# A change to a kernel

A Trainium2 kernel in raw Bass. Each change is traced through the code before it is run; then its result is given, and at the end why.

## The inputs

From the reference program:

~~~python
kernel_name = 'mk_adaln_d2_jaxref_r8_19e8a1'
~~~

The reference program's inputs, by name, type and shape:

~~~text
L0_attn_x: float32 [1, 2048, 128]
L0_attn_ln_w: float32 [4, 128]
L0_attn_ln_b: float32 [4, 128]
L0_attn_log_dt: float32 [4, 128]
L0_attn_A_re_log: float32 [4, 128, 32]
L0_attn_A_im: float32 [4, 128, 32]
L0_attn_C_re: float32 [4, 128, 32]
L0_attn_C_im: float32 [4, 128, 32]
L0_attn_D_skip: float32 [4, 128]
L0_attn_W_out: float32 [4, 256, 128]
L0_attn_b_out: float32 [4, 256]
L0_ffn_P_w: float32 [64, 128]
L0_ffn_U1: float32 [12, 64]
L0_ffn_U2: float32 [12, 64]
L0_ffn_U3: float32 [12, 64]
L0_ffn_W1: float32 [12, 512, 128]
L0_ffn_W2: float32 [12, 128, 512]
L0_ffn_b2: float32 [12, 128]
L0_c: float32 [1, 128]
L0_wmod: float32 [128, 768]
L1_attn_Wq: float32 [128, 128]
L1_attn_Wf: float32 [128, 128]
L1_attn_Wi: float32 [128, 128]
L1_attn_Wo: float32 [128, 128]
L1_ffn_wqkv: float32 [2, 128, 1536]
L1_ffn_q_scale: float32 [2, 64]
L1_ffn_k_scale: float32 [2, 64]
L1_ffn_wo: float32 [2, 512, 128]
L1_ffn_ln_g: float32 [2, 128]
L1_ffn_ln_b: float32 [2, 128]
L1_ffn_w1: float32 [2, 128, 682]
L1_ffn_b1: float32 [2, 682]
L1_ffn_w2: float32 [2, 341, 128]
L1_ffn_b2: float32 [2, 128]
L1_c: float32 [1, 128]
L1_wmod: float32 [128, 768]
~~~

## The kernel

This version passes the check below. Parts that the changes do not touch are left out, as marked.

~~~python
import math
from contextlib import ExitStack
import numpy as np
import concourse.bass as bass
from concourse import mybir
F32 = mybir.dt.float32
F32R = mybir.dt.float32r
ALU = mybir.AluOpType
ACT = mybir.ActivationFunctionType
AX = mybir.AxisListType
P = 128
N_TOK = 2048
TILES = N_TOK // P
BLOCKS = N_TOK // 512
EPS_LN = 1e-5
S4_LAYERS = 4
MODES = 32
GROUPS = P // MODES
HG = P // GROUPS
CHUNK = 64
CHUNKS = N_TOK // CHUNK
# ... lines 22 to 25 left out
PIECE = HG // PIECES
# ... lines 27 to 32 left out
DEPTH, HEADS, HEAD_DIM, WINDOW = 2, 8, 64, 64
# ... lines 34 to 55 left out
def exponents():
    near, far = CHUNK - 1 - np.arange(CHUNK), CHUNK * np.arange(CHUNKS)
# ... lines 58 to 69 left out
    def link(self, instruction):
        self.mark(instruction)
        self.wait()
# ... lines 73 to 80 left out
def program(nc, dram, out):
    ctx = ExitStack()
    with ctx:
        sems = {}
        def sem(name):
            if name not in sems:
                sems[name] = ctx.enter_context(nc.semaphore(name))
            return sems[name]
# ... lines 89 to 100 left out
        rest = ctx.enter_context(nc.sbuf_tensor("rest", [P, ARENA - KEPT - MAIN], F32))
# ... lines 102 to 105 left out
        bank = [psum[:, 512 * i:512 * (i + 1)] for i in range(8)]
# ... lines 107 to 112 left out
        def carve(at, *dims, parts=P):
            n = int(np.prod(dims))
            for start, end, tensor in stretches:
                if start <= at and at + n <= end:
                    return shaped(tensor[0:parts, at - start:at - start + n], dims)
            raise ValueError(f"{dims} at {at} is not within a stretch")
        top = [0]
        def keep(*dims, parts=P):
# ... lines 121 to 124 left out
            at = top[0]
            top[0] += n
            return carve(at, *dims, parts=parts)
        def keep_both(name, *dims):
            return keep(*dims), shaped(short[name][:, :], dims)
        xT = keep(N_TOK)
        hT = keep(N_TOK)
        ident = keep(P)
# ... lines 133 to 149 left out
        turn_mark = keep(2)
        warm = keep(1 + 3 * S4_LAYERS)
        top[0] = phase_base = KEPT
        zu = keep(P, CHUNKS)
# ... lines 154 to 161 stand in the diff
        expo = carve(at_back, HG * (CHUNK + CHUNKS))[CHUNK:P]
        dtaT = carve(at_back + HG * (CHUNK + CHUNKS), S4_LAYERS * P)[CHUNK:P]
        pow_re = [keep(HG, CHUNK) for _ in range(2)]
        pow_im = [keep(HG, CHUNK) for _ in range(2)]
# ... lines 166 to 171 stand in the diff
        glu_sig = states.rearrange("p a b c -> p (a b c)")
        k_rows = yT[:, 0:PIECE * CHUNK].rearrange("p (a b) -> p a b", a=PIECE)
        per_layer = S4_LAYERS * HG
        prm4 = carve(at_states, S4_LAYERS * 5, HG).rearrange("p (l i) h -> p l i h", l=S4_LAYERS)
        exps4, dta4 = (carve(at_states + i * per_layer, S4_LAYERS, 2, HG) for i in (5, 7))
        inverse4, square4, res_t, res_s = (carve(at_states + i * per_layer, S4_LAYERS, HG) for i in (9, 10, 11, 12))
        tanh4, r_chunk4, res_re, res_im = (keep(S4_LAYERS, HG) for _ in range(4))
# ... lines 179 to 184 left out
        weighted = keep(P)
        powers_of = keep(CHUNK + CHUNKS)
        mean_col = keep(1)
        sel_re = keep(HG, GROUPS)
# ... lines 189 to 195 stand in the diff
        g_im = keep(HG, CHUNKS)
        decay = keep(HG, CHUNKS)
        small = [keep(HG) for _ in range(14)]
        ones = keep(CHUNKS - 1)
        h_sq = [b_re.rearrange("p h c -> p (h c)")[:, 512 * i:512 * i + 512] for i in range(2)]
        z_rows = [(b_im, s_a)[i // 2].rearrange("p h c -> p (h c)")[:, 512 * (i % 2):512 * (i % 2) + 512].rearrange("p (t h) -> p t h", t=4)
                  for i in range(BLOCKS)]
        u_re, u_im = (glu_sig[:, i * HG * CHUNKS:(i + 1) * HG * CHUNKS].rearrange("p (h c) -> p h c", c=CHUNKS) for i in (0, 1))
# ... lines 204 to 213 left out
        y_part = [keep(512) for _ in range(2)]
# ... lines 215 to 260 left out
        kv = [keep(N_TOK) for _ in range(2)]
        state = [keep(N_TOK) for _ in range(2)]
        read = [keep(N_TOK) for _ in range(2)]
# ... lines 264 to 267 left out
        ff_norm = carve(at_heads, TILES, P)
# ... lines 269 to 288 left out
        def ln_pe_tokens(pe, src, written=None):
            for b in range(BLOCKS):
                if written is not None:
                    written(b)
                for t in range(4):
                    c = 4 * b + t
                    last = nc.tensor.transpose(bank[b][:, t * P:(t + 1) * P], src[:, c * P:(c + 1) * P], ident)
                last.then_inc(sem("ln_tokens"), 1)
        def ln_pe_back(pe, n, normed, first=4):
            for b in range(BLOCKS):
                pe.wait_ge(sem("ln_normed" if b < 2 else "ln_normed_late"), n * 2 + b % 2 + 1)
                for t in range(4):
                    c = 4 * b + t
                    last = nc.tensor.transpose(bank[first + b][:, t * P:(t + 1) * P], normed[:, c, :], ident)
                last.then_inc(sem("ln_back"), 1)
# ... lines 304 to 314 left out
        def ln_dve(dve, n, normed, dst, scale, bias, first=4):
            ln_dve_stats(dve, n)
            dve.wait_ge(sem("ln_rstd"), n * 2 + 1)
            for b in range(2):
                for t in range(4):
                    c = 4 * b + t
                    last = nc.vector.tensor_scalar(normed[:, c, :], bank[b][:, t * P:(t + 1) * P],
                                                   mean_var[:, c, 0:1], rstd[:, c:c + 1],
                                                   ALU.subtract, ALU.mult)
                last.then_inc(sem("ln_normed"), 1)
            for b in range(2):
                dve.wait_ge(sem("ln_back"), n * BLOCKS + b + 1)
                nc.vector.tensor_scalar(dst[:, 512 * b:512 * b + 512], bank[first + b][:, :], scale, bias,
                                        ALU.mult, ALU.add).then_inc(sem("ln_out_dve"), 1)
        def ln_dve_normed(dve, n, normed):
            for b in range(BLOCKS):
                dve.wait_ge(sem("ln_rstd"), n * 2 + b // 2 + 1)
                for t in range(4):
                    c = 4 * b + t
                    last = nc.vector.tensor_scalar(normed[:, c, :], bank[b][:, t * P:(t + 1) * P],
                                                   mean_var[:, c, 0:1], rstd[:, c:c + 1],
                                                   ALU.subtract, ALU.mult)
                last.then_inc(sem("ln_normed" if b < 2 else "ln_normed_late"), 1)
        def ln_dve_out(dve, n, dst, scale, bias):
            for b in range(BLOCKS):
                dve.wait_ge(sem("ln_back"), n * BLOCKS + b + 1)
                nc.vector.tensor_scalar(dst[:, 512 * b:512 * b + 512], bank[b][:, :], scale, bias,
                                        ALU.mult, ALU.add).then_inc(sem("ln_out_dve" if b < 2 else "ln_out_late"), 1)
        def ln_pool(pool, n):
            G_ = nc.gpsimd
            for half in range(2):
                tiles = slice(8 * half, 8 * half + 8)
                pool.wait_ge(sem("ln_aggr"), n * TILES + 8 * (half + 1))
                G_.tensor_tensor(var_eps[:, tiles], mean_var[:, tiles, 1], eps_col[:, tiles], ALU.add).then_inc(sem("ln_eps"), 1)
# ... lines 349 to 354 left out
        def ln_act(act, n, normed, dst, scale, bias, first=4):
# ... lines 356 to 362 left out
            for b in (2, 3):
                act.wait_ge(sem("ln_back"), n * BLOCKS + b + 1)
# ... lines 365 to 371 left out
        far_of = lambda first: psum[:, 512 * first:512 * first + FAR_COLS].rearrange("p (h c) -> p h c", c=CHUNKS)
        NEAR_COLS, FAR_COLS = HG * CHUNK, HG * CHUNKS
        CENTRED, SCORED = ((0, 1, 4, 5), (0, 1, 2, 3)), ((2, 3, 0, 1), (7, 5, 4, 6))
        BACKS = HG // 2
        EARLY = (BACKS, 10, 10, 10)
        def turned_back(N, q):
            late = N == 1 and q >= EARLY[1]
            return bank[(4, 5)[q % 2] if late else ((6, 7), (1, 0), (1, 3), (1, 3))[N][q % 2]]
# ... lines 380 to 408 stand in the diff
        def far_angles(G):
            return far_of(FAR_FIRST[G]) if G else outer_far
        def exponent_space(G):
            return outer_exp[G] if G < 2 else near(HIGH_BANKS)
        def s4_dve_near_turns(dve, G):
            dve.wait_ge(sem("s4_rounded"), ANGLE[f"near{G}"])
            nc.vector.scalar_tensor_tensor(turns, turns, MAGIC, near_angles(G),
                                           ALU.subtract, ALU.subtract).then_inc(sem("s4_turns"), 1)
        def s4_dve_far_turns(dve, G):
            dve.wait_ge(sem("s4_rounded"), ANGLE[f"far{G}"])
            nc.vector.scalar_tensor_tensor(far_turns, far_turns, MAGIC, far_angles(G), ALU.subtract, ALU.subtract).then_inc(sem("s4_turns"), 1)
        def s4_dve_powers(dve, G):
            V = nc.vector
            p_re, p_im, mag = pow_re[G % 2], pow_im[G % 2], exponent_space(G)
            dve.wait_ge(sem("s4_sin"), G * 2 + 2)
            dve.wait_ge(sem("s4_mag"), G + 1)
            if G:
                dve.wait_ge(sem("s4_sel"), G)
            V.tensor_copy(small[12], p_re[:, :, FIRST])
            V.tensor_copy(small[13], mag[:, :, FIRST]).then_inc(sem("s4_pow"), 1)
            dve.wait_ge(sem("s4_pow"), G * 3 + 1)
            V.tensor_tensor(p_im, p_im, mag, ALU.mult).then_inc(sem("s4_pow"), 1)
            V.scalar_tensor_tensor(p_re, p_re, 1.0, mag, ALU.subtract, ALU.mult, reverse0=True).then_inc(sem("s4_pow"), 1)
        def s4_dve_eps(dve, N, b):
            dve.wait_ge(sem("s4_var"), N * BLOCKS + b + 1)
            nc.vector.tensor_scalar(var_eps[:, 4 * b:4 * b + 4], bank[CENTRED[N > 0][b]][:, 0:4], EPS_LN, None, ALU.add).then_inc(sem("s4_var_eps"), 1)
        def s4_dve_z_rows(dve, N, b):
            dve.wait_ge(sem("s4_rstd"), N * BLOCKS + b + 1)
            dve.wait_ge(sem("s4_z_ps"), N * BLOCKS + b + 1)
            for t in range(4):
                c = 4 * b + t
                last = nc.vector.scalar_tensor_tensor(z_rows[b][:, t, :], bank[SCORED[N > 0][b]][:, t * P:(t + 1) * P],
                                                      rstd[:, c:c + 1], ln_wb[:, 1, :], ALU.mult, ALU.add)
            last.then_inc(sem("s4_z_rows"), 1)
        tokens = zu[0:CHUNK].rearrange("p h (t half) -> p half t h", half=2)
        def z_half(b, half):
            return tokens[:, half, 4 * b:4 * b + 4, :], z_rows[b][CHUNK * half:CHUNK * half + CHUNK]
        def s4_dve_z(dve, N, b):
            dve.wait_ge(sem("s4_z_rows"), N * 6 + b + 1)
# ... lines 448 to 460 stand in the diff
                dve.wait_ge(sem("s4_z_rows"), b + 1)
# ... lines 462 to 468 stand in the diff
            s4_dve_z_rows(dve, N, 0)
            s4_dve_eps(dve, N, 2)
            s4_dve_z_rows(dve, N, 1)
            s4_dve_eps(dve, N, 3)
# ... lines 473 to 476 left out
        def s4_dve_glu(dve, link, L, b):
# ... lines 478 to 480 left out
            sl = slice(512 * b, 512 * b + 512)
            link(V.scalar_tensor_tensor(glu_sig[:, sl], bank[GATED[b % 2]][:, :], b_out[:, 0:1],
                                        glu_sig[:, sl], ALU.add, ALU.mult))
            V.tensor_tensor(hT[:, sl], hT[:, sl], glu_sig[:, sl], ALU.add).then_inc(sem("s4_h"), 1)
# ... lines 485 to 495 stand in the diff
            V.tensor_tensor(b_re, in_re, phi_c, ALU.mult)
            V.tensor_tensor(s_a, in_im, phi_s, ALU.mult)
            V.tensor_tensor(b_im, in_im, phi_c, ALU.mult)
            link(V.tensor_tensor(s_b, in_re, phi_s, ALU.mult))
# ... lines 500 to 507 stand in the diff
            V.tensor_tensor_scan(flat(s_a), flat(decay), flat(b_re), 0.0, ALU.mult, ALU.add)
            link(V.tensor_tensor_scan(flat(s_b), flat(decay), flat(b_im), 0.0, ALU.mult, ALU.add))
            c1 = CHUNKS - 1
            sa_, sb_, gr, gi = (t[:, :, 0:c1] for t in (s_a, s_b, g_re, g_im))
            dve.wait_ge(sem("s4_phases"), L + 1)
            V.memset(u_re[:, :, 0], 0.0)
            V.memset(u_im[:, :, 0], 0.0)
            V.tensor_tensor(b_re[:, :, 0:c1], sa_, gr, ALU.mult)
            link(V.tensor_tensor(b_im[:, :, 0:c1], sb_, gi, ALU.mult))
            V.tensor_tensor(u_re[:, :, 1:CHUNKS], b_re[:, :, 0:c1], b_im[:, :, 0:c1], ALU.subtract).then_inc(sem("s4_u"), 1)
            V.tensor_tensor(sa_, sa_, gi, ALU.mult)
            link(V.tensor_tensor(sb_, sb_, gr, ALU.mult))
            V.scalar_tensor_tensor(u_im[:, :, 1:CHUNKS], sa_, -1.0, sb_, ALU.mult, ALU.subtract).then_inc(sem("s4_u"), 1)
            if L + 2 < S4_LAYERS:
                s4_dve_powers(dve, L + 2)
# ... lines 523 to 525 left out
            V.transpose(yT.rearrange("p (c i) -> p i c", i=CHUNK), y_act).then_inc(sem("s4_yT"), 1)
            if L + 3 < S4_LAYERS:
                s4_dve_near_turns(dve, L + 3)
# ... lines 529 to 534 left out
            else:
                for b in range(BLOCKS):
# ... lines 537 to 539 left out
                    V.scalar_tensor_tensor(xT[:, sl], hT[:, sl], gate[:, 2:3], xT[:, sl], ALU.mult, ALU.add).then_inc(sem("x_s4"), 1)
        def s4_pe_dta(pe, where):
            pe.wait_ge(sem("s4_dta"), 1)
            for G in range(S4_LAYERS):
                last = nc.tensor.transpose(bank[where][0:2 * HG, P * G:P * (G + 1)], dta4[:, G].rearrange("p a h -> p (a h)"), ident)
# ... lines 545 to 550 left out
        def s4_pe_far_angles(pe, G):
            for k in range(2):
                at = NEAR_COLS + 512 * k
                last = nc.tensor.matmul(bank[FAR_FIRST[G] + k][:, :], dtaT[HG:2 * HG, P * G:P * (G + 1)], expo[HG:2 * HG, at:at + 512], start=True, stop=True)
# ... lines 555 to 559 left out
        def s4_pe_kernel(pe, G):
            T = nc.tensor
            pe.wait_ge(sem("s4_sel"), G + 1)
            for hh in range(HG):
                q, at = hh // PIECE, CHUNK * (hh % PIECE)
                dst = bank[KERNEL[G]][32 * q:32 * q + GROUPS, at:at + CHUNK - 1]
                T.matmul(dst, sel_re[:, hh, :], pow_re[G % 2][:, hh, 1:CHUNK], start=True, stop=False)
                T.matmul(dst, sel_im[:, hh, :], pow_im[G % 2][:, hh, 1:CHUNK], start=False, stop=True)
            for q in range(PIECES):
                dst, hs = bank[KERNEL[G]][32 * q:32 * q + GROUPS, :].rearrange("p (h j) -> p h j", j=CHUNK)[:, :, CHUNK - 1], slice(PIECE * q, PIECE * (q + 1))
                T.matmul(dst, sel[:, 0, :], small[8][:, hs], start=True, stop=False)
                last = T.matmul(dst, ident[0:GROUPS, 0:GROUPS], skip[:, G, hs], start=False, stop=True)
            last.then_inc(sem("s4_k_ps"), 1)
        def s4_pe_back(pe, N, groups):
            for q in groups:
                if q >= 2:
                    pe.wait_ge(sem("s4_back"), N * BACKS + q - 1)
                for i in range(4):
                    last = nc.tensor.transpose(turned_back(N, q)[0:CHUNK, i * P:(i + 1) * P], (pow_re, pow_im)[i % 2][N % 2][:, 2 * q + i // 2, :], ident)
# ... lines 579 to 590 left out
        def s4_pe_z(pe, N, b):
# ... lines 592 to 595 left out
            if N == 0 and b >= 2:
                pe.wait_ge(sem("s4_var_eps"), b - 1)
# ... lines 598 to 605 left out
        def s4_pe_first_norm(pe):
# ... lines 607 to 615 left out
            pe.wait_ge(sem("s4_pow"), 3)
            s4_pe_back(pe, 0, range(4))
            s4_pe_var(pe, 0, 2)
            s4_pe_z(pe, 0, 2)
# ... lines 620 to 625 stand in the diff
                pe.wait_ge(sem("s4_sig"), L * BLOCKS + b)
            nc.tensor.matmul(bank[GATE][:, :], w_out[:, P:2 * P], rhs, start=True, stop=True).then_inc(sem("s4_gate_ps"), 1)
            if b == 1 and L + 2 < S4_LAYERS:
                pe.wait_ge(sem("s4_turns"), ANGLE[f"far{L + 2}"])
# ... lines 630 to 632 left out
        def s4_pe_layer(pe, L, more):
            T = nc.tensor
            pe.wait_ge(sem("s4_back"), (L + 1) * BACKS)
            for name, n in (("s4_z_rows", 6), ("s4_z_pool", 2), ("s4_z_second", 4)):
# ... lines 637 to 643 left out
            if L == 0:
# ... lines 645 to 648 left out
                pe.wait_ge(sem("s4_turns"), ANGLE["near2"])
                s4_pe_exponents(pe, 2)
                pe.wait_ge(sem("s4_k_rows"), 1)
                pe.wait_ge(sem("s4_pow"), 6)
                s4_pe_back(pe, 1, range(EARLY[1]))
                pe.wait_ge(sem("s4_turns"), ANGLE["far1"])
# ... lines 655 to 657 left out
            if L and more:
                pe.wait_ge(sem("s4_in"), L + 1)
                pe.wait_ge(sem("s4_pow"), (L + 2) * 3)
                s4_pe_kernel(pe, L + 1)
                s4_pe_back(pe, L + 1, range(EARLY[L + 1]))
            if L + 2 < S4_LAYERS:
                pe.wait_ge(sem("s4_pow"), (L + 3) * 3)
# ... lines 665 to 691 left out
            if more:
# ... lines 693 to 706 left out
                for _ in range(4):
# ... lines 708 to 710 left out
        def s4_act_rates(act):
# ... lines 712 to 714 left out
            act.wait_ge(sem("s4_dta"), 1)
# ... lines 716 to 720 left out
        def s4_act_round_near(act, G):
            if G < 2:
                act.wait_ge(sem("s4_outer"), OUTER[f"near{G}"])
            else:
                act.wait_ge(sem("s4_x_ps"), PRODUCT[f"near{G}"])
            if G:
                act.wait_ge(sem("s4_sin"), G * 2)
            nc.scalar.activation(turns, near_angles(G), ACT.Copy, bias=MAGIC).then_inc(sem("s4_rounded"), 1)
        def s4_act_sines_near(act, G):
            A = nc.scalar
            p_re, p_im = pow_re[G % 2], pow_im[G % 2]
            act.wait_ge(sem("s4_turns"), ANGLE[f"near{G}"])
# ... lines 733 to 738 left out
        def s4_act_round_far(act, G):
            if G == 0:
                act.wait_ge(sem("s4_outer"), OUTER["far0"])
            else:
                act.wait_ge(sem("s4_x_ps"), PRODUCT[f"far{G}"])
                act.wait_ge(sem("s4_sin_far"), G * 3)
                act.wait_ge(sem("s4_phases"), 1)
            nc.scalar.activation(far_turns, far_angles(G), ACT.Copy, bias=MAGIC).then_inc(sem("s4_rounded"), 1)
        def s4_act_sines_far(act, G):
            A = nc.scalar
            c, s_ = phi_re, phi_im
            act.wait_ge(sem("s4_turns"), ANGLE[f"far{G}"])
            if G:
                act.wait_ge(sem("s4_turned"), G)
                act.wait_ge(sem("s4_phases"), G)
            A.activation(s_, far_turns, ACT.Sin, scale=-TURN)
            A.activation(c, far_turns, ACT.Sin, scale=-TURN / 2).then_inc(sem("s4_sin_far"), 1)
# ... lines 756 to 759 left out
        def s4_act_magnitudes(act, G):
            if G < 2:
                act.wait_ge(sem("s4_outer"), OUTER[f"exp{G}"])
            else:
                act.wait_ge(sem("s4_x_ps"), PRODUCT[f"exp{G}"])
            where = exponent_space(G)
            nc.scalar.activation(where, where, ACT.Exp).then_inc(sem("s4_mag"), 1)
# ... lines 767 to 771 left out
        def s4_act_square(act, N, b):
            act.wait_ge(sem("s4_centred"), N * BLOCKS + b + 1)
            if N and b == 0:
                act.wait_ge(sem("s4_phases"), N + 1)
            nc.scalar.activation(h_sq[b % 2], bank[CENTRED[N > 0][b]][:, :], ACT.Square).then_inc(sem("s4_sq"), 1)
        def s4_act_z(act, N, b):
            act.wait_ge(sem("s4_z_rows"), N * 6 + b + 1)
            nc.scalar.activation(*z_half(b, 1), ACT.Copy).then_inc(sem("s4_z_second"), 1)
        def s4_act_k_rows(act, G):
            act.wait_ge(sem("s4_k_ps"), G + 1)
            if G:
                act.wait_ge(sem("s4_k_out"), G * 64)
            for q in range(PIECES):
                r = slice(32 * q, 32 * q + GROUPS)
                last = nc.scalar.activation(k_rows[r, :, :], bank[KERNEL[G]][r, :].rearrange("p (a b) -> p a b", a=PIECE), ACT.Copy)
            last.then_inc(sem("s4_k_rows"), 1)
        def s4_act_sigmoid(act, L, b):
            act.wait_ge(sem("s4_gate_ps"), L * BLOCKS + b + 1)
            nc.scalar.activation(glu_sig[:, 512 * b:512 * b + 512], bank[GATE][:, :],
                                 ACT.Sigmoid, bias=b_out[:, 1:2]).then_inc(sem("s4_sig"), 1)
        def s4_act_layer(act, L, more):
            A = nc.scalar
# ... lines 794 to 799 stand in the diff
                s4_act_sines_far(act, L + 1)
                if L == 0:
                    s4_act_magnitudes(act, 2)
                s4_act_back(act, L + 1, range(EARLY[L + 1]))
# ... lines 804 to 811 left out
            if L + 3 < S4_LAYERS:
                s4_act_round_near(act, L + 3)
            if ahead:
                s4_act_round_far(act, L + 2)
# ... lines 816 to 834 left out
        def s4_pool_decay(pool, G):
            if G:
                pool.wait_ge(sem("s4_u"), G * 2)
            nc.gpsimd.tensor_tensor(decay[:, :, 1:CHUNKS], r_chunk4[:, G].unsqueeze(2).to_broadcast([P, HG, CHUNKS - 1]),
                                    ones.unsqueeze(1).to_broadcast([P, HG, CHUNKS - 1]), ALU.mult).then_inc(sem("s4_decay"), 1)
        def s4_pool_outer(pool, where, G, part, powers):
            wide = [P, HG, powers.shape[-1]]
            nc.gpsimd.tensor_tensor(where, dta4[:, G, part, :].unsqueeze(2).to_broadcast(wide), powers.unsqueeze(1).to_broadcast(wide),
                                    ALU.mult).then_inc(sem("s4_outer"), 1)
# ... lines 844 to 848 left out
        def s4_pool_coefficients(pool, chain, G):
            TT = nc.gpsimd.tensor_tensor
            link = chain.link
            s1, s3, s4_, s5, s6, s7, cd_re, c2_im, c2_re, cd_im, sq, mag1 = small[1], small[3], small[4], small[5], small[6], small[7], small[8], small[9], small[10], small[11], small[12], small[13]
            s0, s2 = res_re[:, G], res_im[:, G]
            pool.wait_ge(sem("s4_pow"), (G + 1) * 3)
            if G:
# ... lines 856 to 862 stand in the diff
            link(nc.gpsimd.tensor_scalar(s1, mag1, 1.0, None, ALU.add))
            link(TT(s1, s1, tanh4[:, G], ALU.mult))
            link(TT(s3, sq, s1, ALU.mult))
            link(TT(s1, s1, s3, ALU.subtract))
            link(TT(s1, s1, sq, ALU.subtract))
            TT(s3, s0, s1, ALU.mult)
            TT(s4_, s2, e_im, ALU.mult)
            TT(s5, s0, e_im, ALU.mult)
            link(TT(s6, s2, s1, ALU.mult))
            TT(cd_re, s3, s4_, ALU.subtract)
            link(TT(cd_im, s5, s6, ALU.add))
            TT(s3, cd_re, w_re, ALU.mult)
            TT(s4_, cd_im, w_im, ALU.mult)
            TT(s5, cd_re, w_im, ALU.mult)
            link(TT(s6, cd_im, w_re, ALU.mult))
            TT(c2_re, s3, s4_, ALU.subtract)
            TT(c2_im, s5, s6, ALU.add).then_inc(sem("s4_coef"), 1)
            pool.wait_ge(sem("s4_coef"), G + 1)
            wide = [P, HG, GROUPS]
            TT(sel_re, sel[:, 0, :].unsqueeze(1).to_broadcast(wide), c2_re.unsqueeze(2).to_broadcast(wide), ALU.mult)
            TT(sel_im, sel[:, 1, :].unsqueeze(1).to_broadcast(wide), c2_im.unsqueeze(2).to_broadcast(wide), ALU.mult).then_inc(sem("s4_sel"), 1)
# ... lines 884 to 890 stand in the diff
            pool.wait_ge(sem("s4_sin_far"), G * 3 + 3)
            TT(g_re, phi_re, c2r, ALU.mult)
            TT(g_im, phi_re, c2i, ALU.mult)
            TT(g_x, phi_im, c2i, ALU.mult)
            chain.link(TT(g_y, phi_im, c2r, ALU.mult))
            TT(g_re, g_re, g_x, ALU.subtract)
            TT(g_im, g_im, g_y, ALU.add).then_inc(sem("s4_phases"), 1)
            pool.wait_ge(sem("s4_phases"), G + 1)
        def s4_pool_rstd(pool, N, b):
            tiles = slice(4 * b, 4 * b + 4)
            pool.wait_ge(sem("s4_var_eps"), N * BLOCKS + b + 1)
            nc.gpsimd.tensor_tensor(rstd[:, tiles], var_eps[:, tiles], neg_half[:, tiles], ALU.pow).then_inc(sem("s4_rstd"), 1)
        def s4_pool_norm(pool, N):
            for b in range(BLOCKS):
                s4_pool_rstd(pool, N, b)
            s4_pool_z(pool, N)
        def s4_pool_z(pool, N):
            for b in range(2):
                pool.wait_ge(sem("s4_z_rows"), N * 6 + b + 1)
                nc.gpsimd.tensor_copy(*z_half(b, 0)).then_inc(sem("s4_z_pool"), 1)
        def s4_pool_layer(pool, chain, L, more):
            if more:
                s4_pool_phases(pool, chain, L + 1)
                if L + 2 < S4_LAYERS:
                    s4_pool_coefficients(pool, chain, L + 2)
                s4_pool_decay(pool, L + 1)
                s4_pool_weighted(pool, L + 1)
                s4_pool_norm(pool, L + 1)
        def s4_sp_powers(sp, G, groups=range(GROUPS)):
            sp.wait_ge(sem("s4_pow"), (G + 1) * 3)
            for ri, src in ((0, pow_re[G % 2]), (1, pow_im[G % 2])):
                for g in groups:
                    at = CHUNK + MODES * ri
                    sp.dma_start(tp[at:at + MODES, HG * g:HG * (g + 1), :], src[32 * g:32 * g + 32]).then_inc(sem("s4_pow_moved"), 16)
# ... lines 925 to 931 left out
        def s4_sp_toeplitz(sp, G, groups=range(GROUPS)):
            sp.wait_ge(sem("s4_k_out"), (G + 1) * 64)
            for g in groups:
                src = bass.AP(tensor=k_pad.tensor, offset=g * HG * 2 * CHUNK, ap=[[1, CHUNK], [2 * CHUNK, HG], [1, CHUNK]])
                sp.dma_start(tp[0:CHUNK, HG * g:HG * (g + 1), :], src).then_inc(sem("s4_toep_in"), 16)
        def s4_sp_layer(sp, L):
# ... lines 938 to 940 left out
            if more:
                sp.wait_ge(sem("s4_z_rows"), one * 6)
                sp.dma_start(ln_wb, dram["ln_wb"][L + 1]).then_inc(sem("s4_ln_in"), 16)
            for ri, src in ((0, u_re), (1, u_im)):
                sp.wait_ge(sem("s4_u"), L * 2 + ri + 1)
                for g in range(GROUPS):
                    at = CHUNK + MODES * ri
                    sp.dma_start(zu[at:at + MODES, HG * g:HG * (g + 1), :], src[32 * g:32 * g + 32]).then_inc(sem("s4_u_moved"), 16)
            if more:
                s4_sp_k_out(sp, L + 1)
                sp.wait_ge(sem("s4_tp_free"), one)
                s4_sp_toeplitz(sp, L + 1)
                s4_sp_powers(sp, L + 1)
                sp.wait_ge(sem("s4_h"), one * BLOCKS)
        SPREAD = 4
        ROUTED = {name: n + 1 for n, name in enumerate([f"addr{b}" for b in range(BLOCKS)] + ["logit0", "logit1"] + [f"wT{b}" for b in range(BLOCKS)]
# ... lines 957 to 989 left out
        def moe_dve(dve, link):
# ... lines 991 to 1013 left out
            V.tensor_tensor(g3(logit), g3(logit), top8[:, :, 0:1].to_broadcast(wide), ALU.subtract).then_inc(sem("moe_shifted"), 1)
# ... lines 1015 to 1028 left out
        def moe_dve_blocks(dve, chain):
# ... lines 1030 to 1044 left out
            def low(b, e):
                dve.wait_ge(sem("moe_x_high"), b * EXPERTS + e + 1)
                V.tensor_tensor(x_low_s[:, e % AHEAD, :], x_low[:, e % AHEAD, :], x_high_s[:, e % AHEAD, :],
                                ALU.subtract).then_inc(sem("moe_x_low"), 1)
            def block_of_tokens(b, more):
# ... lines 1050 to 1055 left out
                for m in range(HID_CHUNKS):
                    dve.wait_ge(sem("moe_hid_high"), b * HID_CHUNKS + m + 1)
                    V.tensor_tensor(hid_low_s[:, m, :], hid_low[:, m, :], hid_high_s[:, m, :],
                                    ALU.subtract).then_inc(sem("moe_hid_low"), 1)
                dve.wait_ge(sem("moe_share_in2"), b * 16 + 16)
                for e in range(EXPERTS):
# ... lines 1062 to 1064 left out
                    if e:
                        dve.wait_ge(sem("moe_y_read"), b * EXPERTS + e + 3)
                        if e > 1:
                            chain.wait()
# ... lines 1069 to 1075 left out
                chain.wait()
# ... lines 1077 to 1079 left out
                V.scalar_tensor_tensor(xT[:, cols], y_acc, gate[:, 5:6], xT[:, cols],
                                       ALU.mult, ALU.add).then_inc(sem("moe_x"), 1)
# ... lines 1082 to 1169 left out
        def gla_dve(dve, link):
# ... lines 1171 to 1191 left out
            for v in range(LIN_DIM):
# ... lines 1193 to 1200 left out
                V.tensor_tensor_scan(state[i], keepT, kv[i], 0.0, ALU.mult, ALU.add).then_inc(sem("gla_state"), 1)
            for b in range(BLOCKS):
                dve.wait_ge(sem("gla_o_ps"), b + 1)
                sl = slice(512 * b, 512 * b + 512)
                V.scalar_tensor_tensor(xT[:, sl], bank[4 + b][:, :], gate[:, 8:9], xT[:, sl], ALU.mult, ALU.add).then_inc(sem("x_s4"), 1)
# ... lines 1206 to 1327 left out
        def ff_pool_layer(pool, chain, L):
            for c in range(TILES + 1):
                i = c % TURNED
                if c < TILES:
                    pool.wait_ge(sem("ff_rot"), L * 2 * TILES + 2 * c + 1)
                    nc.gpsimd.tensor_tensor(q_rot[:, i], q_rot[:, i], rot_tmp[:, 2 * (c % 2)], ALU.add).then_inc(sem("ff_q"), 1)
                if c:
                    pool.wait_ge(sem("ff_inv"), L * TILES + c)
                    chain.wait()
# ... lines 1337 to 1354 left out
            def scales(b):
                tiles = slice(4 * b, 4 * b + 4)
                pool.wait_ge(sem("ln_aggr"), (LN_FF + L) * TILES + 4 * b + 4)
                nc.gpsimd.tensor_tensor(var_eps[:, tiles], mean_var[:, tiles, 1], eps_col[:, tiles], ALU.add).then_inc(sem("ln_eps"), 1)
# ... lines 1359 to 1372 left out
        def ff_dve(dve, chain):
# ... lines 1374 to 1387 left out
            for L in range(DEPTH):
                dve.wait_ge(sem("ff_tables"), L + 1)
                for c in range(TILES + 1):
                    i = c % 2
                    for j, dst in ((0, q_rot), (1, k_rot)):
# ... lines 1393 to 1406 left out
                        if j == 1 and c:
                            dve.wait_ge(sem("ff_norm"), L * TILES + c)
                            V.reciprocal(inv_norm[:, c - 1], norms[:, c - 1]).then_inc(sem("ff_inv"), 1)
                    if c < TILES:
                        V.tensor_reduce(norms[:, c].rearrange("p j h -> p (j h)"),
                                        squares[:, 2 * i:2 * i + 2].rearrange("p j (h d) -> p (j h) d", h=HEADS),
                                        AX.X, ALU.add).then_inc(sem("ff_norm2"), 1)
# ... lines 1414 to 1425 left out
                def inverse_sums(c):
                    dve.wait_ge(sem("at_exp"), L * 2 * TILES + 2 * c + 2)
                    V.reciprocal(row_sum[:, c % 2], row_sum[:, c % 2]).then_inc(sem("at_inv"), 1)
                def attended(b):
                    dve.wait_ge(sem("at_wo_ps"), L * BLOCKS + b + 1)
                    sl = slice(512 * b, 512 * b + 512)
                    V.tensor_tensor(hT[:, sl], hT[:, sl], bank[7][:, :], ALU.add).then_inc(sem("at_h"), 1)
# ... lines 1433 to 1447 left out
                def normalised_out(b):
                    dve.wait_ge(sem("ln_back"), (LN_FF + L) * BLOCKS + b + 1)
                    V.tensor_scalar(nT[:, 512 * b:512 * b + 512], bank[NORM_BANKS[b]][:, :], cols[:, 7:8], cols[:, 8:9],
                                    ALU.mult, ALU.add).then_inc(sem("ln_out_dve"), 1)
                def gated(b, i):
                    size = FF_CHUNKS[i][1]
                    dve.wait_ge(sem("ff_gelu"), L * N_FF * BLOCKS + N_FF * b + i + 1)
                    V.scalar_tensor_tensor(ff_h[0:size, N_FF * (b % 2) + i, :], bank[FF_BANKS[i][0]][0:size, :], cols[0:size, i:i + 1],
                                           ff_g[0:size, i, :], ALU.add, ALU.mult).then_inc(sem("ff_act"), 1)
                def fed(b):
                    dve.wait_ge(sem("ff_y_ps"), L * BLOCKS + b + 1)
                    sl = slice(512 * b, 512 * b + 512)
                    V.scalar_tensor_tensor(hT[:, sl], bank[FED_BANKS[b % 2]][:, :], cols[:, 6:7], hT[:, sl], ALU.add, ALU.add).then_inc(sem("ff_x"), 1)
                    if L + 1 == DEPTH:
                        dve.wait_ge(sem("ff_x"), L * BLOCKS + b + 1)
                        V.scalar_tensor_tensor(xT[:, sl], hT[:, sl], gate[:, 11:12], xT[:, sl], ALU.mult, ALU.add).then_inc(sem("x_s4"), 1)
# ... lines 1464 to 1509 left out
        def ff_pe(pe):
# ... lines 1511 to 1514 left out
            for L in range(DEPTH):
# ... lines 1516 to 1543 left out
                def score(c):
# ... lines 1545 to 1550 left out
                    for m in range(HEADS // 2):
                        done = m == HEADS // 2 - 1
                        for w in range(2):
                            for r in range(2):
                                rows, at = slice(HEAD_DIM * r, HEAD_DIM * (r + 1)), m * P + (0 if w else first)
# ... lines 1556 to 1564 left out
                def values(c):
                    p = c % 2
                    for m in range(HEADS // 2):
                        for w, v in enumerate((v_mix[:, c % (2 * MIXED)], v_tok[:, c])):
                            for r in range(2):
                                at = HEAD_DIM * (2 * m + r)
                                last = T.matmul(bank[6][HEAD_DIM * r:HEAD_DIM * (r + 1), m * P + WINDOW * w:m * P + WINDOW * (w + 1)],
                                                v[:, at:at + HEAD_DIM], probsT[:, p, 4 * r + m, WINDOW * w:WINDOW * (w + 1)], start=True, stop=True)
                    last.then_inc(sem("at_o_ps"), 1)
                def tokens(b):
                    pe.wait_ge(sem("ff_s"), L * 2 * BLOCKS + BLOCKS + b + 1)
                    for t in range(4):
                        c = 4 * b + t
                        last = T.transpose(bank[NORM_BANKS[b]][:, t * P:(t + 1) * P], sT[:, c * P:(c + 1) * P], ident)
                    last.then_inc(sem("ln_tokens"), 1)
                def turned_back(b):
                    pe.wait_ge(sem("ln_normed"), OUT_OF_FF + L * BLOCKS + b + 1)
                    for t in range(4):
                        last = T.transpose(bank[NORM_BANKS[b]][:, t * P:(t + 1) * P], ff_tokens[:, b % 2, t, :], ident)
                    last.then_inc(sem("ln_back"), 1)
                def normed(b):
                    pe.wait_ge(sem("ln_out_dve"), OUT_OF_FF + L * BLOCKS + b + 1)
                def both(b, i):
                    (at, size), (a_bank, g_bank) = FF_CHUNKS[i], FF_BANKS[i]
# ... lines 1589 to 1592 left out
                    T.matmul(bank[g_bank][0:size, :], wf1_sb[:, FF + at:FF + at + size], rhs, start=True, stop=True)
                    T.matmul(bank[a_bank][0:size, :], wf1_sb[:, at:at + size], rhs,
                             start=True, stop=True).then_inc(sem("ff_ag_ps"), 1)
                def feed(b):
# ... lines 1597 to 1601 left out
                    for i, (at, size) in enumerate(FF_CHUNKS):
# ... lines 1603 to 1611 left out
                for c in range(TILES + 1):
# ... lines 1613 to 1616 left out
                    if c < TILES:
                        for r in range(2):
                            pe.wait_ge(sem("at_P"), L * 2 * TILES + 2 * c + r + 1)
                            for m in range(HEADS // 2):
                                last = T.transpose(bank[4 + r][:, m * P:(m + 1) * P], probs[:, c % 2, 4 * r + m, :], ident)
# ... lines 1622 to 1655 left out
        def _(sp):
            sp.dma_start(prm4, dram["prm"].rearrange("l p i h -> p l i h")).then_inc(sem("s4_prm_in"), 16)
            sp.dma_start(ident, dram["ident"]).then_inc(sem("consts_in"), 16)
            sp.dma_start(xT, dram["xT"]).then_inc(sem("x_in"), 16)
            sp.dma_start(cond, dram["cond"]).then_inc(sem("consts_in"), 16)
            sp.dma_start(wmod_sb, dram["wmod"]).then_inc(sem("expo_in"), 16)
            sp.dma_start(sel, dram["sel"]).then_inc(sem("expo_in"), 16)
            sp.dma_start(skip, dram["skip"].rearrange("l g h -> g l h")).then_inc(sem("expo_in"), 16)
            sp.dma_start(ln_wb, dram["ln_wb"][0]).then_inc(sem("s4_ln_in"), 16)
            sp.dma_start(expo, dram["expo"].rearrange("o (r e) -> (o r) e", r=2 * HG)).then_inc(sem("expo_in"), 16)
# ... lines 1666 to 1680 stand in the diff
            for dst, name in ((pw_sb, "pw"), (u_sb, "u"), (b2_sb, "b2")):
                sp.dma_start(dst, dram[name]).then_inc(sem("late_in"), 16)
            sp.dma_start(w1_low, dram["w1"]).then_inc(sem("moe_w1_in"), 16)
            sp.dma_start(w2_low, dram["w2"]).then_inc(sem("moe_w2_in"), 16)
# ... lines 1685 to 1730 left out
        def _(pool):
# ... lines 1732 to 1734 left out
            chain = Chain(pool, sem("p_chain"))
            chain.link(nc.gpsimd.memset(neg_half, -0.5))
            pool.wait_ge(sem("zero_set"), 4)
            pool.wait_ge(sem("s4_dta"), 1)
            near_powers, far_powers = powers_of[:, 0:CHUNK], powers_of[:, CHUNK:CHUNK + CHUNKS]
            s4_pool_outer(pool, outer_near[0], 0, 1, near_powers)
            s4_pool_outer(pool, outer_exp[0], 0, 0, near_powers)
# ... lines 1742 to 1753 stand in the diff
            for L in range(S4_LAYERS):
                s4_pool_layer(pool, chain, L, more=L < S4_LAYERS - 1)
            ln_pool(pool, LN_B)
            for w_high_s, w_low, w_low_s, n in ((w1_high_s, w1_low, w1_low_s, "1"), (w2_high_s, w2_low, w2_low_s, "2")):
                if n == "2":
                    pool.wait_ge(sem("moe_weight"), 1)
                for e in range(EXPERTS):
                    pool.wait_ge(sem(f"moe_w{n}_high"), e + 1)
                    nc.gpsimd.tensor_tensor(w_low_s[:, e], w_low[:, e], w_high_s[:, e], ALU.subtract).then_inc(sem(f"moe_w{n}_low"), 1)
# ... lines 1763 to 1771 left out
            for L in range(DEPTH):
                ff_pool_layer(pool, chain, L)
# ... lines 1774 to 1776 left out
        def _(act):
            s4_act_rates(act)
            act.wait_ge(sem("consts_in"), 32)
            nc.scalar.activation(cond_sig, cond, ACT.Sigmoid).then_inc(sem("cond"), 1)
            s4_act_dtaT(act, 6)
            s4_act_round_near(act, 0)
# ... lines 1783 to 1792 stand in the diff
            s4_act_back(act, 0, range(BACKS))
# ... lines 1794 to 1800 stand in the diff
            gla_act(act)
            ff_act(act)
            for b in range(BLOCKS):
                act.wait_ge(sem("result_ps"), b + 1)
                nc.scalar.activation(ff_norm[:, 4 * b:4 * b + 4, :], bank[RESULT_BANKS[b]][:, :].rearrange("p (a b) -> p a b", a=4), ACT.Copy).then_inc(sem("result"), 1)
        @block.vector
        def _(dve):
            chain = Chain(dve, sem("v_chain"))
            link = chain.link
            V = nc.vector
            V.memset(s_b[:, 0:2, :], 0.0).then_inc(sem("zero_set"), 1)
            V.memset(decay, 0.0).then_inc(sem("zero_set"), 1)
            V.memset(warm, 0.5)
            counted = far_turns.rearrange("p h c -> p (h c)")[:, 0:2 * CHUNK]
            link(V.memset(counted[:, 0:CHUNK], 1.0))
            link(V.tensor_tensor_scan(counted[:, CHUNK:2 * CHUNK], counted[:, 0:CHUNK], counted[:, 0:CHUNK], -1.0, ALU.mult, ALU.add))
            V.tensor_scalar(powers_of[:, 0:CHUNK], counted[:, CHUNK:2 * CHUNK], -1.0, float(CHUNK - 1), ALU.mult, ALU.add).then_inc(sem("zero_set"), 1)
            V.tensor_scalar(powers_of[:, CHUNK:CHUNK + CHUNKS], counted[:, CHUNK:CHUNK + CHUNKS], float(CHUNK), None, ALU.mult).then_inc(sem("zero_set"), 1)
# ... lines 1819 to 1823 left out
            V.tensor_scalar(centre, ident, 1.0 / P, None, ALU.subtract)
            ln_dve_stats(dve, LN_A)
            s4_dve_near_turns(dve, 0)
# ... lines 1827 to 1829 left out
            V.tensor_scalar(one_plus, bank[7][:, 0:12], 1.0, None, ALU.add).then_inc(sem("cond"), 1)
# ... lines 1831 to 1838 left out
            V.scalar_tensor_tensor(gate, mod_sign, -1.0, mod_abs, ALU.add, ALU.mult)
            for L in range(S4_LAYERS):
                s4_dve_layer(dve, chain, L, more=L < S4_LAYERS - 1)
            moe_dve(dve, link)
            moe_dve_blocks(dve, chain)
            gla_dve(dve, link)
            ff_dve(dve, chain)
        @block.tensor
        def _(pe):
            T = nc.tensor
            pe.wait_ge(sem("consts_in"), 32)
            def busy(n):
                for _ in range(n):
                    T.matmul(bank[5][:, :], ident, xT[:, 0:512], start=True, stop=True)
            s4_pe_dta(pe, 6)
            pe.wait_ge(sem("x_in"), 16)
            ln_pe_tokens(pe, xT)
# ... lines 1856 to 1870 left out
            for b in range(BLOCKS):
                pe.wait_ge(sem("x_s4"), 2 * BLOCKS + b + 1)
                for t in range(4):
                    last = T.transpose(bank[RESULT_BANKS[b]][:, t * P:(t + 1) * P], xT[:, (4 * b + t) * P:(4 * b + t + 1) * P], ident)
                last.then_inc(sem("result_ps"), 1)
def kernel(**inputs):
# ... lines 1877 to 1885 left out
    laid = {
        "ident": np.eye(P, dtype=np.float32),
        "cond": np.stack([arr("L0_c").reshape(P), arr("L1_c").reshape(P)], axis=1),
        "wmod": np.stack([arr("L0_wmod"), arr("L1_wmod")], axis=1),
        "xT": arr("L0_attn_x").reshape(N_TOK, P).T,
# ... lines 1891 to 1905 left out
    for i, (at, size) in enumerate(FF_CHUNKS):
# ... lines 1907 to 1910 left out
    for i, (at, size) in enumerate(FF_CHUNKS):
# ... lines 1912 to 1942 left out
~~~

## The check

Each version is built for the chip and then run in the instruction-level simulator with its race detector on. The run must end, and the outputs must be finite and agree with the reference within bounds. A version can fail by a data race, a semaphore race, a deadlock, NaN or inf, wrong values, a read of memory that it has not written, or a refusal by the build. The simulator fills memory that was never written with NaN and refuses most reads of bytes that still belong to an earlier tile. The race detector takes semaphore waits and drains, with what follows from them, as order. Queue order serves between TensorE's matmuls and transposes, except in the row-tile case below; on another engine it does not order a compute instruction's write after an earlier compute instruction's read, whatever the distance. It also counts as data races, when nothing orders them, two engines on one PSUM bank and 32-partition quadrant, reads included; two matmuls from different row tiles of one tiling mode into one bank and quadrant; and two Pool instructions in which different Q7 cores both read or both write the same 16 partitions, the cores being counted from each operand's start partition. A wait on an engine's compute instruction covers its earlier compute instructions. Most reads of SBUF or PSUM bytes last written under another tensor's name are refused, padding included.

## Change 1, to the kernel above

~~~diff
--- before.py
+++ after.py
@@ -154,8 +154,6 @@
         tp = keep(P, CHUNK)
         wmod_sb = tp.rearrange("p a b -> p (a b)")[:, 0:2 * 768].rearrange("p (a b) -> p a b", a=2)
         at_zu, at_tp = phase_base, phase_base + P * CHUNKS
-        outer_near = [carve(at, HG, CHUNK) for at in (at_zu, at_tp + 2 * HG * CHUNK)]
-        outer_exp = [carve(at, HG, CHUNK) for at in (at_zu + HG * CHUNK, at_tp + 3 * HG * CHUNK)]
         outer_far = carve(at_tp + HG * CHUNK, HG, CHUNKS)
         at_back = top[0]
         back = keep(HG, 2, P, parts=CHUNK)
@@ -166,6 +164,8 @@
         b_re, b_im, s_a, s_b = (keep(HG, CHUNKS) for _ in range(4))
         z_tok = keep(TILES, P)
         yT = z_tok.rearrange("p a b -> p (a b)")
+        outer_near = [carve(at_zu, HG, CHUNK), pow_re[1]]
+        outer_exp = [carve(at_zu + HG * CHUNK, HG, CHUNK), yT.rearrange("p (h j) -> p h j", j=CHUNK)]
         at_states = top[0]
         states = keep(HG, 2, CHUNKS)
         y_act = states.rearrange("p a b c -> p (a b c)").rearrange("p (i h) -> p i h", h=HG)
@@ -189,7 +189,6 @@
         sel_im = keep(HG, GROUPS)
         turns = keep(HG, CHUNK)
         far_turns = keep(HG, CHUNKS)
-        first_g_x = yT[:, HG * CHUNKS:2 * HG * CHUNKS].rearrange("p (h c) -> p h c", c=CHUNKS)
         phi_re = keep(HG, CHUNKS)
         phi_im = keep(HG, CHUNKS)
         g_re = keep(HG, CHUNKS)
@@ -380,29 +379,35 @@
         GATED, GATE, KERNEL = (4, 6), 5, (0, 2, 0, 0)
         NEAR_FIRST, FAR_FIRST = (4, 4, 4, 0), (0, 2, 6, 6)
         PRODUCT = {name: n + 1 for n, name in enumerate(("near2", "far1", "exp2", "near3", "far2", "exp3", "far3"))}
-        OUTER = {name: n + 1 for n, name in enumerate(("near0", "exp0", "far0", "exp1", "near1"))}
+        OUTER = {name: n + 1 for n, name in enumerate(("near0", "exp0", "far0", "near1", "exp1"))}
         ANGLE = {name: n + 1 for n, name in enumerate(("near0", "far0", "near1", "near2", "far1", "near3", "far2", "far3"))}
         def s4_dve_rates(dve, link):
             V = nc.vector
             dve.wait_ge(sem("s4_rates"), 1)
             V.scalar_tensor_tensor(dta4[:, :, 0, :], exps4[:, :, 1, :], -1.0, exps4[:, :, 0, :], ALU.mult, ALU.mult)
             V.scalar_tensor_tensor(dta4[:, :, 1, :], prm4[:, :, 2, :], 1.0 / (2 * math.pi), exps4[:, :, 0, :], ALU.mult, ALU.mult).then_inc(sem("s4_dta"), 1)
-        def s4_dve_residues(dve, link):
+        def s4_dve_inverse(dve, link):
             V = nc.vector
             V.tensor_tensor(square4, exps4[:, :, 1, :], exps4[:, :, 1, :], ALU.mult)
             link(V.tensor_tensor(inverse4, prm4[:, :, 2, :], prm4[:, :, 2, :], ALU.mult))
             link(V.scalar_tensor_tensor(inverse4, square4, 1.0, inverse4, ALU.mult, ALU.add))
-            link(V.reciprocal(inverse4, inverse4))
+            V.reciprocal(inverse4, inverse4).then_inc(sem("s4_dta"), 1)
+        def s4_pool_residues(pool, chain):
+            TT = nc.gpsimd.tensor_tensor
+            link = chain.link
             a_im, c_re, c_im = (prm4[:, :, i, :] for i in (2, 3, 4))
             e_are = exps4[:, :, 1, :]
-            V.tensor_tensor(res_re, c_im, a_im, ALU.mult)
-            V.tensor_tensor(res_t, c_re, e_are, ALU.mult)
-            V.tensor_tensor(res_im, c_re, a_im, ALU.mult)
-            link(V.tensor_tensor(res_s, c_im, e_are, ALU.mult))
-            V.tensor_tensor(res_re, res_re, res_t, ALU.subtract)
-            link(V.tensor_tensor(res_im, res_im, res_s, ALU.add))
-            V.scalar_tensor_tensor(res_re, res_re, 2.0, inverse4, ALU.mult, ALU.mult)
-            V.scalar_tensor_tensor(res_im, res_im, -2.0, inverse4, ALU.mult, ALU.mult).then_inc(sem("s4_dta"), 1)
+            TT(res_re, c_im, a_im, ALU.mult)
+            TT(res_t, c_re, e_are, ALU.mult)
+            TT(res_im, c_re, a_im, ALU.mult)
+            link(TT(res_s, c_im, e_are, ALU.mult))
+            TT(res_re, res_re, res_t, ALU.subtract)
+            link(TT(res_im, res_im, res_s, ALU.add))
+            pool.wait_ge(sem("s4_dta"), 2)
+            TT(res_re, res_re, inverse4, ALU.mult)
+            link(TT(res_im, res_im, inverse4, ALU.mult))
+            nc.gpsimd.tensor_scalar(res_re, res_re, 2.0, None, ALU.mult)
+            link(nc.gpsimd.tensor_scalar(res_im, res_im, -2.0, None, ALU.mult))
         def near_angles(G):
             first = NEAR_FIRST[G]
             return outer_near[G] if G < 2 else near(psum[:, 512 * first:512 * first + NEAR_COLS])
@@ -448,13 +453,14 @@
             nc.vector.tensor_copy(*z_half(b, 0)).then_inc(sem("s4_z_rows"), 1)
         def s4_dve_first_norm(dve, link):
             s4_dve_eps(dve, 0, 0)
+            s4_dve_inverse(dve, link)
             s4_dve_eps(dve, 0, 1)
             s4_dve_powers(dve, 0)
             s4_dve_z_rows(dve, 0, 0)
             s4_dve_z_rows(dve, 0, 1)
+            s4_dve_near_turns(dve, 1)
             s4_dve_eps(dve, 0, 2)
             s4_dve_eps(dve, 0, 3)
-            s4_dve_residues(dve, link)
             s4_dve_z_rows(dve, 0, 2)
             s4_dve_z_rows(dve, 0, 3)
             for b in range(BLOCKS):
@@ -462,7 +468,6 @@
                 nc.vector.tensor_copy(*z_half(b, 1)).then_inc(sem("s4_z_second"), 1)
             for b in (2, 3):
                 s4_dve_z(dve, 0, b)
-            s4_dve_near_turns(dve, 1)
         def s4_dve_norm(dve, N):
             s4_dve_eps(dve, N, 0)
             s4_dve_eps(dve, N, 1)
@@ -485,11 +490,17 @@
         def s4_dve_layer(dve, chain, L, more):
             V = nc.vector
             link = chain.link
+            if L == 0:
+                dve.wait_ge(sem("s4_coef"), 1)
             for k in range(PIECES):
                 dve.wait_ge(sem("s4_in_ps"), L * PIECES + k + 1)
                 last = V.transpose(glu_sig[:, 512 * k:512 * k + 512], bank[k][:, :])
             last.then_inc(sem("s4_in"), 1)
             dve.wait_ge(sem("s4_in"), L + 1)
+            if L == 0:
+                s4_dve_powers(dve, 1)
+                s4_dve_near_turns(dve, 2)
+                dve.wait_ge(sem("s4_phases"), 1)
             dve.wait_ge(sem("s4_sin_far"), L * 3 + 3)
             phi_c, phi_s = phi_re, phi_im
             in_re, in_im = states[:, :, 0, :], states[:, :, 1, :]
@@ -500,8 +511,6 @@
             V.tensor_tensor(b_re, b_re, s_a, ALU.add).then_inc(sem("s4_turned"), 1)
             link(V.tensor_tensor(b_im, b_im, s_b, ALU.subtract))
             if L == 0:
-                s4_dve_near_turns(dve, 2)
-                s4_dve_powers(dve, 1)
                 s4_dve_far_turns(dve, 1)
             flat = lambda t: t.rearrange("p h c -> p (h c)")
             dve.wait_ge(sem("s4_decay"), L + 1)
@@ -620,6 +629,9 @@
             s4_pe_var(pe, 0, 3)
             s4_pe_z(pe, 0, 3)
             s4_pe_back(pe, 0, range(4, BACKS))
+            pe.wait_ge(sem("s4_var_eps"), BLOCKS)
+            for _ in range(2):
+                nc.tensor.matmul(bank[5][:, :], ident, xT[:, 0:512], start=True, stop=True)
         def s4_pe_glu(pe, L, b):
             rhs = yT[:, 512 * b:512 * b + 512]
             if b:
@@ -794,6 +806,8 @@
             ahead = L + 2 < S4_LAYERS
             if ahead:
                 s4_act_sines_near(act, L + 2)
+            if L == 0:
+                s4_act_round_far(act, 1)
             if L and ahead:
                 s4_act_magnitudes(act, L + 2)
             if more:
@@ -856,7 +870,6 @@
                 pool.wait_ge(sem("s4_k_ps"), G)
             else:
                 pool.wait_ge(sem("s4_rates"), 2)
-                pool.wait_ge(sem("s4_dta"), 2)
             p_re, p_im = pow_re[G % 2], pow_im[G % 2]
             e_im = p_im[:, :, FIRST]
             w_re, w_im = p_re[:, :, FIRST], p_im[:, :, FIRST]
@@ -884,7 +897,7 @@
         def s4_pool_phases(pool, chain, G):
             TT = nc.gpsimd.tensor_tensor
             cc = [P, HG, CHUNKS]
-            g_x, g_y = (s_b, b_re) if G else (first_g_x, far_turns)
+            g_x, g_y = (s_b, b_re) if G else (s_b, far_turns)
             c2r, c2i = small[10].unsqueeze(2).to_broadcast(cc), small[9].unsqueeze(2).to_broadcast(cc)
             if G:
                 pool.wait_ge(sem("s4_u"), G * 2)
@@ -1666,15 +1679,10 @@
             sp.wait_ge(sem("zero_set"), 1)
             sp.dma_start(k_pad[:, CHUNK:2 * CHUNK], s_b.rearrange("p h c -> p (h c)")[:, 0:CHUNK]).then_inc(sem("to_dram"), 16)
             sp.wait_ge(sem("s4_turns"), ANGLE["far0"])
-            s4_sp_powers(sp, 0, (0, 1))
-            sp.wait_ge(sem("s4_turns"), ANGLE["near1"])
-            s4_sp_powers(sp, 0, (2,))
+            s4_sp_powers(sp, 0)
             s4_sp_k_out(sp, 0)
             sp.wait_ge(sem("to_dram"), 16)
-            s4_sp_toeplitz(sp, 0, (0, 1, 2))
-            sp.wait_ge(sem("s4_pow"), 6)
-            s4_sp_powers(sp, 0, (3,))
-            s4_sp_toeplitz(sp, 0, (3,))
+            s4_sp_toeplitz(sp, 0)
             for L in range(S4_LAYERS):
                 s4_sp_layer(sp, L)
             sp.wait_ge(sem("x_s4"), BLOCKS)
@@ -1742,12 +1750,17 @@
             s4_pool_outer(pool, outer_far, 0, 1, far_powers)
             ln_pool(pool, LN_A)
             s4_pool_weighted(pool, 0)
+            s4_pool_outer(pool, outer_near[1], 1, 1, near_powers)
+            pool.wait_ge(sem("ln_back"), BLOCKS)
             s4_pool_outer(pool, outer_exp[1], 1, 0, near_powers)
-            s4_pool_outer(pool, outer_near[1], 1, 1, near_powers)
-            s4_pool_norm(pool, 0)
+            s4_pool_rstd(pool, 0, 0)
+            s4_pool_rstd(pool, 0, 1)
+            s4_pool_residues(pool, chain)
             pool.wait_ge(sem("expo_in"), 64)
             s4_pool_coefficients(pool, chain, 0)
-            pool.wait_ge(sem("s4_z_rows"), 6)
+            s4_pool_rstd(pool, 0, 2)
+            s4_pool_rstd(pool, 0, 3)
+            s4_pool_z(pool, 0)
             s4_pool_phases(pool, chain, 0)
             s4_pool_decay(pool, 0)
             s4_pool_coefficients(pool, chain, 1)
@@ -1783,10 +1796,10 @@
             s4_act_magnitudes(act, 0)
             s4_act_round_far(act, 0)
             s4_act_sines_near(act, 0)
-            s4_act_magnitudes(act, 1)
+            s4_act_round_near(act, 1)
             s4_act_square(act, 0, 0)
             s4_act_square(act, 0, 1)
-            s4_act_round_near(act, 1)
+            s4_act_magnitudes(act, 1)
             s4_act_sines_far(act, 0)
             s4_act_square(act, 0, 2)
             s4_act_square(act, 0, 3)
@@ -1794,7 +1807,6 @@
             s4_act_sines_near(act, 1)
             s4_act_round_near(act, 2)
             s4_act_k_rows(act, 0)
-            s4_act_round_far(act, 1)
             for L in range(S4_LAYERS):
                 s4_act_layer(act, L, more=L < S4_LAYERS - 1)
             moe_act(act)
~~~

### Trace

1. Hunks in order.
- `outer_near[1]` moves from tp to `pow_re[1]`, and `outer_exp[1]` from tp to all of yT. `first_g_x` goes.
- OUTER swaps near1 and exp1.
- The residues split: the inverse stays on DVE, the rest moves to Pool.
- `s4_dve_first_norm`: the inverse comes after eps 0, and near turns 1 come earlier.
- `s4_dve_layer`, L=0: adds waits on `s4_coef` 1 and `s4_phases` 1. `s4_dve_powers(dve, 1)` and near turns 2 run right after `s4_in`.
- PE gains two filler matmuls into bank 5.
- ACT: `s4_act_round_far(act, 1)` moves into layer 0; round_near(1) and magnitudes(1) trade places.
- Pool coefficients drop the wait on `s4_dta` 2. Phases 0 use `s_b` as g_x.
- SP loads tp undivided. The Pool order is rewritten.

2. Are the counts still matched? Pool issues near0, exp0, far0, near1, exp1, so near1 is 4 and exp1 is 5, as the new OUTER says. ACT rounds near0, far0, near1, near2, far1, with `s4_rounded` values 1 to 5 in ANGLE's order. The printed DVE turns for near1, near2, far1 keep that order too. The counts agree.

3. Can the start-up deadlock? ACT's round_near(1) needs `s4_outer` 4, which Pool gives before its new wait on `ln_back`. That wait needs four PE transposes of the first norm, which precede the S4 work. Squares 0 and 1 do not depend on exp1. DVE eps 0 and 1 give `s4_var_eps` 2, Pool then gives rstd 0 and 1, and DVE's z_rows 0 and 1 proceed. Residues need `s4_dta` 2, from the inverse placed before eps 1. No cycle shows in the printed lines.

4. Are the Pool residues legal and ordered? They use SBUF only. Pool has waited on `s4_dta` 1, whose DVE producer waited on `s4_rates` 1, so exps4 and prm4 are present. `inverse4` is read after `pool.wait_ge(sem("s4_dta"), 2)`. Each dependent pair has a link between, and the last link precedes the coefficients. prm4 and exps4 share bytes with `states`, which DVE's transposes into `glu_sig` overwrite. The new `dve.wait_ge(sem("s4_coef"), 1)` follows the residues on Pool and closes that overlap.

5. near1 in `pow_re[1]`: Pool writes it, ACT rounds it, and DVE reads it in near turns 1. sines_near(1) waits on `s4_turns` 3 before it writes `pow_re[1]`, so the old angles are finished with by then.

6. The filler matmuls write bank 5, which held CENTRED block 3. `s4_var_eps` 4 means DVE has read that bank's variance, and the variance itself came after ACT's square. These PE writes are ordered.

7. exp1 in yT: does anything else write yT between magnitudes(1) and the last read by powers 1? The shape is 32 × 64 = 2048 columns, all of yT. The first norm's tiles are presumably there earlier, and `ln_back` 4 says PE has read them. The next writer is `s4_act_k_rows(act, 0)`, because `k_rows = yT[:, 0:PIECE * CHUNK]`. With PIECES 4 and HG 32, PIECE is 8 and that is columns 0 to 511. It writes rows 0–3, 32–35, 64–67 and 96–99. Those are heads 0 to 7 of `outer_exp[1]` in 16 partitions.

8. Is that write ordered after powers 1? The reads are `V.tensor_copy(small[13], mag[:, :, FIRST])` and the two products with `mag`, on DVE after `s4_in` 1. The write waits only on `s4_k_ps` 1, since G is 0. Ahead of it on ACT are sines_near(1), which powers 1 itself waits for, and round_near(2), which waits on `s4_x_ps` 1 and `s4_sin` 4. Neither follows powers 1. DVE's near turns 2 cannot help: they wait for round_near(2), not the reverse.

9. Could PE supply the order through kernel 0? `s4_pe_kernel` waits on `s4_sel` 1, from Pool's coefficients 0, which need only `s4_pow` 3. In the layer, PE runs `pe.wait_ge(sem("s4_turns"), ANGLE["near2"])`, exponents 2, then `pe.wait_ge(sem("s4_k_rows"), 1)`, then `pe.wait_ge(sem("s4_pow"), 6)`. Kernel 0 must come before the `s4_k_rows` wait, and since those lines are printed without a gap, before the near2 wait as well. Its exact line is left out (645–648 or earlier). Near 2 and far 1 products must also precede exponents 2 by PRODUCT's order, so that gap has little room. The first printed `s4_pow` 6 wait comes after the `s4_k_rows` wait, so it cannot guard the write.

10. What happens in time? Bank 0 is both `KERNEL[0]` and input piece 0, so kernel 0 either follows `s4_in` 1 or precedes the input matmuls. If it follows, PE and ACT run toward k_rows while DVE runs powers 1 from the same semaphore. If it precedes, the write is earlier still. In both cases nothing printed orders ACT's overwrite against DVE's reads. In the version before, exp1 lay in tp and SP held tp group 3 behind `s4_pow` 6; that protection does not carry over to yT.

11. `s_b` as g_x: SP's DMA into k_pad reads `s_b`, and its `to_dram` is waited on by SP. Pool's printed path to phases 0 has no wait on `to_dram`, nor on anything SP posts after it. The skill's DMA page says only the full completion count shows a DMA to be done. Some left-out line may cover this, so it stays a second, weaker suspicion. DVE's later writes to `s_b` follow the added `s4_phases` 1 wait.

12. tp loads: with outer 1 gone, only wmod and outer_far remain in tp, and the wait on far0 covers outer_far. The moved round_far(1) waits on `s4_phases` 1, after which far_turns is free of g_y.

13. Weighing: the strongest finding is ACT's k_rows(0) overwriting part of `outer_exp[1]` in yT with no order against DVE's powers 1. The `s_b` DMA read comes next. Wrong values could follow from a late read, but the race detector would report first. The remaining doubt is a left-out PE wait ahead of kernel 0. The forecast is a data race.

Verdict before the run: it fails with a data race (chance of passing: 23 in 100).

### Result

The version failed with a data race.

~~~text
RaceCondition: Single-core race (core 0)
WRITE(rest) without proper synchronization with prior op READ(rest) which is DVE instruction #117, but this WRITE is only synchronized with DVE instructions through #113.
Prior Instruction I-2872 : DVE TensorScalarPtr out=[dt.float32@main_set+22528:[[32768, 128], [1, 2048]]] in=[dt.float32@main_set+22528:[[32768, 128], [1, 2048]], 1, dt.float32@rest_set:[[15104, 128], [1, 2048]]] op0=AluOpType.subtract reverse0=True op1=AluOpType.mult reverse1=False apply_transpose=False is_tensor_scalar_addr=False is_scalar_tensor_tensor=True is_tensor_tensor_scan=False negate_second_output=False  update:S[s4_pow]++1
Current Instruction I-1284 : ACT Activation wait:S[s4_k_ps]>=1 out=[dt.float32@rest_set:[[15104, 4], [1, 512]]] in=[dt.float32@psum_set:[[4096, 4], [1, 512]], 0, 1, 0] func=ActivationFunctionType.Copy 
~~~

## Trying a fix

Steps 7 to 9 found this. The WRITE, I-1284, is `s4_act_k_rows(act, 0)`, with only `s4_k_ps` 1. The READ, DVE #117, I-2872, is the last `mag` product of powers 1; sync reaches only #113. The k_rows write needs `s4_pow` 6. Step 11's unordered `s_b` DMA read gets the same care.

~~~diff
--- before.py
+++ after.py
@@ -794,4 +794,6 @@
             if G:
                 act.wait_ge(sem("s4_k_out"), G * 64)
+            else:
+                act.wait_ge(sem("s4_pow"), 6)
             for q in range(PIECES):
                 r = slice(32 * q, 32 * q + GROUPS)
@@ -903,4 +905,6 @@
                 pool.wait_ge(sem("s4_u"), G * 2)
             pool.wait_ge(sem("s4_sin_far"), G * 3 + 3)
+            if G == 0:
+                pool.wait_ge(sem("to_dram"), 16)
             TT(g_re, phi_re, c2r, ALU.mult)
             TT(g_im, phi_re, c2i, ALU.mult)
~~~

Count 6 is posted by the reading product itself, so the overwrite follows every read of `mag`. Powers 1 needs sines and magnitudes that ACT issues earlier, and PE reaches its `s4_k_rows` wait only after near turns 2, behind powers 1, so no cycle shows. The `to_dram` wait depends only on an early DMA. Left-out PE lines, or a second race among the moved buffers, remain the risk. Chance of passing: 69 in 100.

The patched version passed the check.

The run confirms that the patched version passes the check; it was not run on a chip. The `s4_pow` wait cures the fault and gives up the overlap of `s4_act_k_rows(act, 0)` with powers 1. The `to_dram` wait was not tested alone: "Step 11's unordered `s_b` DMA read" guesses at left-out lines, which may already order it, so that hunk is not proven needed. The change's buffer moves all stay.

## Why change 1 failed

The deciding rule is the check's: the race detector takes waits and what follows from them as order, and nothing ordered this overwrite after DVE's reads. Before the change the magnitudes lay in group 3 of `tp`, which SP loaded only after `s4_pow` 6. The Trainium skill's architecture overview calls unsynchronised access by parallel engines a real hazard, so a chip could compute layer-1 powers from kernel rows, depending on timing (not run).

The trace in hindsight. Steps 7 and 8 decided it: they named the write and the missing order that the message prints, and its read among three, with the right extent (512 columns, heads 0 to 7, 16 partitions in all).

Step 9 is false in "which need only `s4_pow` 3": coefficients 0 also follow `s4_rates` 2, `expo_in` 64 and, through the residues, `s4_dta` 2. None of these follows powers 1, so the finding stands. Step 3 is false in "four PE transposes": `ln_pe_back` posts `ln_back` once per block of four, so the count of 4 stands for 16 transposes; its conclusion is not affected.

Kernel 0's place in step 9 rested on left-out lines, and step 7's "presumably" was a guess. Step 11's doubt about `s_b` stays open for the change as made: the patched version keeps `s_b` as g_x but adds its own `to_dram` wait, so its pass does not show whether a left-out line already gave that order.

To carry over. When a scratch operand moves into another buffer, list that buffer's next writers on every engine and check that each is ordered after the last read, by a wait or an explicit drain of its own or by what follows from earlier waits and drains; a wait that guarded the old place does not move along.
